# A change to a kernel

A Trainium2 kernel in raw Bass. Each change is traced through the code before it is run; then its result is given, and at the end why.

## The inputs

From the reference program:

~~~python
kernel_name = 'mk_adaln_d1_jaxref_r4_f00bca'
_drawn_inputs = setup_inputs
def setup_inputs(seed: int=0):
    np.random.seed(seed)
    _w = jnp.asarray
    def _L0_attn_setup():
        import jax, jax.numpy as jnp
        import numpy as np
        EPS = 1e-08
        def _combine(c1, c2):
            a1, b1 = c1
            a2, b2 = c2
            return (a1 * a2, a2 * b1 + b2)
        key = jax.random.key(seed)
        ks = jax.random.split(key, 5)
        B, S, D = (4, 512, 256)
        H = 2 * D
        x = jax.random.normal(ks[0], (B, S, D), dtype=jnp.float32)
        rms_scale = jnp.ones((D,), dtype=jnp.float32)
        split_scale = jax.random.uniform(ks[1], (D,), dtype=jnp.float32)
        W_K = jax.random.normal(ks[2], (D, H), dtype=jnp.float32) * D ** (-0.5)
        W_ugg = jax.random.normal(ks[3], (D, 3 * H), dtype=jnp.float32) * D ** (-0.5)
        W_out = jax.random.normal(ks[4], (H, D), dtype=jnp.float32) * H ** (-0.5)
        return {'x': x, 'rms_scale': rms_scale, 'split_scale': split_scale, 'W_K': W_K, 'W_ugg': W_ugg, 'W_out': W_out}
    _L0_attn_in = _L0_attn_setup()
    def _L0_ffn_setup():
        import jax, jax.numpy as jnp
        import numpy as np
        N_EMBED = 256
        FFN_HIDDEN = 1024
        NUM_EXPERTS = 8
        TOP_K = 2
        key = jax.random.key(seed)
        ks = jax.random.split(key, 8)
        d, f, E = (N_EMBED, FFN_HIDDEN, NUM_EXPERTS)
        s_d = 1.0 / np.sqrt(d)
        s_f = 1.0 / np.sqrt(f)
        return {'x': jax.random.normal(ks[0], (2, 512, d), dtype=jnp.float32), 'Wg': jax.random.uniform(ks[1], (d, E), jnp.float32, -s_d, s_d), 'bg': jax.random.uniform(ks[2], (E,), jnp.float32, -s_d, s_d), 'W1': jax.random.uniform(ks[3], (E, d, f), jnp.float32, -s_d, s_d), 'b1': jax.random.uniform(ks[4], (E, f), jnp.float32, -s_d, s_d), 'W2': jax.random.uniform(ks[5], (E, f, d), jnp.float32, -s_f, s_f), 'b2': jax.random.uniform(ks[6], (E, d), jnp.float32, -s_f, s_f)}
    _L0_ffn_in = _L0_ffn_setup()
    _L0_c = _w((lambda *s: np.random.randn(*s).astype(np.float32) * 0.05)(4, 256))
    _L0_wmod = _w((lambda *s: np.random.randn(*s).astype(np.float32) * 0.05)(256, 6 * 256) * 256 ** (-0.5))
    _d = {'L0_attn_x': _L0_attn_in['x'], 'L0_attn_rms_scale': _L0_attn_in['rms_scale'], 'L0_attn_split_scale': _L0_attn_in['split_scale'], 'L0_attn_W_K': _L0_attn_in['W_K'], 'L0_attn_W_ugg': _L0_attn_in['W_ugg'], 'L0_attn_W_out': _L0_attn_in['W_out'], 'L0_ffn_Wg': _L0_ffn_in['Wg'], 'L0_ffn_bg': _L0_ffn_in['bg'], 'L0_ffn_W1': _L0_ffn_in['W1'], 'L0_ffn_b1': _L0_ffn_in['b1'], 'L0_ffn_W2': _L0_ffn_in['W2'], 'L0_ffn_b2': _L0_ffn_in['b2'], 'L0_c': _L0_c, 'L0_wmod': _L0_wmod}
    _x0 = _d['L0_attn_x']
    _d['L0_attn_x'] = jax.random.normal(jax.random.fold_in(jax.random.key(seed), 1), (4, 1024, 256), dtype=_x0.dtype)
    del _x0
    return _d
def setup_inputs(seed=0):
    import zlib
    import numpy as np
    out = dict(_drawn_inputs(seed))
    spreads = {'L0_attn_rms_scale': (1.0, 0.6)}
    factors = {'L0_attn_split_scale': 4.433,
     'L0_attn_W_K': 8.0,
     'L0_ffn_bg': 8.0,
     'L0_ffn_b1': 25.42,
     'L0_ffn_b2': 8.0}
    for name, (base, spread) in spreads.items():
        noise = np.random.default_rng([zlib.crc32(name.encode()), seed]).standard_normal(out[name].shape)
        drawn = base * np.exp(spread * noise) if base else spread * noise
        out[name] = jnp.asarray(drawn.astype(out[name].dtype))
    for name, factor in factors.items():
        out[name] = (out[name] * factor).astype(out[name].dtype)
    return out
~~~

## The kernel

This version passes the check below. Parts that the changes do not touch are left out, as marked.

~~~python
from contextlib import ExitStack
import concourse.bass as bass
from concourse import mybir
F32 = mybir.dt.float32
F32R = mybir.dt.float32r
BF16 = mybir.dt.bfloat16
I32 = mybir.dt.int32
ALU = mybir.AluOpType
ACT = mybir.ActivationFunctionType
AX = mybir.AxisListType.X
D = 256
H = 512
E = 8
FF = 1024
NF = FF // 128
T = 512
TE = 256
MW = 8
DW = D + MW
NG = 8
NB = 4
TOK = NG * T
CAP = TOK
MAGIC = 0x5F3759DF
NE0, NE = 5, 7
SPARE = E * CAP + E * 256
SENT = 16 * 8
KINDS = (("k_ready", 0), ("in_gated", 2), ("scanned", 1), ("o_gated", 3))
X_LOADED = ("x_loaded0", "x_loaded1", "x_loaded2")
SEMAPHORES = (
    "x_loaded0", "x_loaded1", "x_loaded2", "wk_loaded", "wugg_loaded", "wout_loaded", "wmod_loaded", "wmod2_loaded",
    "vec_loaded", "gate_loaded", "b2_loaded0", "b2_loaded1", "const_made", "iota_made", "vec_turned", "vec_copied", "c_sigmoid",
    "c_silu", "scale_made", "mod_made", "mod0_copied", "mod_copied", "mod_guarded", "mod_written", "mod_loaded0",
    "mod_loaded1", "mod_loaded2", "zero_made", "pads_zeroed", "w_high", "w_low", "wout_gated",
    "x_stats", "x_scaled", "h_ready", "h_squared", "rms_ready", "xn_ready", "xn_turned", "xn_high", "xn_low",
    "hx_ready", "main_done", "in_gated", "k_ready", "out_gated", "u_gated", "w_ready", "scanned",
    "o_gated", "projected", "x2_ready", "x2_stored0", "x2_stored1",
    "x2_summed", "x2_mean", "x2_squared", "x2_stats", "x2_scaled", "x2_scaled_last", "h2_ready", "h2_ready_last", "h2_turned", "h2t_copied", "logits_done",
    "chosen", "ranked", "ranks_read", "places_ready", "sent0", "sent4", "sent5", "sent6", "counted", "first_bound", "second_bound",
# ... lines 40 to 46 stand in the diff
    x_rows = x.rearrange("b s d -> (b s) d")
    out_rows = out.rearrange("b s d -> (b s) d")
    Xd = nc.dram_tensor("disp_x", (SPARE + 128, DW), F32, kind="Internal").ap()
    Xm = Xd.rearrange("r (q c) -> (r q) c", c=MW)
    modd = nc.dram_tensor("mod_rows", (NB, 6 * D), F32, kind="Internal").ap()
    def rows(t, g):
        return t[g * T:(g + 1) * T, :].rearrange("(j p) d -> p j d", p=128)
    with ExitStack() as ctx:
        def sb(stack, name, shape, dt=F32):
            return stack.enter_context(nc.sbuf_tensor(name, shape, dt))
        h2all = sb(ctx, "h2all", [128, 4 * NG, DW])
        wraw0 = sb(ctx, "wraw", [128, 4096])
        mb = sb(ctx, "mb", [128, 3, 6 * D])
        x2b = sb(ctx, "x2b", [128, 2, 4, D])
        ident = sb(ctx, "ident", [128, 128])
        upper = sb(ctx, "upper", [128, 128], BF16)
        ones = sb(ctx, "ones", [128, 128], BF16)
        zcol = sb(ctx, "zcol", [128, 1])
        vrow = sb(ctx, "vrow", [76, 128])
        vT = sb(ctx, "vT", [128, 76])
        sv = sb(ctx, "sv", [128, 2])
        sgc = sb(ctx, "sgc", [128, 8])
        scT = sb(ctx, "scT", [128, 2, NB])
        wg = sb(ctx, "wg", [128, 2, E])
        bgb = sb(ctx, "bgb", [128, E])
        ioi = sb(ctx, "ioi", [128, 210], I32)
        iof = sb(ctx, "iof", [128, 210])
        bst = sb(ctx, "bst", [128, 2, 4, 6])
        mv = sb(ctx, "mv", [128, 2, 4, 2])
        nt = sb(ctx, "nt", [128, 8, 4])
        rsn = sb(ctx, "rsn", [128, 2, 2, 4])
        ss = sb(ctx, "ss", [128, 2, 4])
        rin = sb(ctx, "rin", [128, 2, 4])
        rsn2 = sb(ctx, "rsn2", [128, 2, 2, 4])
        sm2 = sb(ctx, "sm2", [128, 3, 4])
        Lg = sb(ctx, "Lg", [128, 4, E])
        mx1 = sb(ctx, "mx1", [128, 4])
        mx2 = sb(ctx, "mx2", [128, 4])
        rt = sb(ctx, "rt", [128, 4, 4, E])
        rmin = sb(ctx, "rmin", [128, 4])
        sel = sb(ctx, "sel", [128, 2, 4, E])
        selb = sb(ctx, "selb", [128, 4, E], BF16)
        csum = sb(ctx, "csum", [128, E], BF16)
        pos = sb(ctx, "pos", [128, 2, 4 * NG], I32)
        exw = sb(ctx, "exw", [128, 4, E + 1])
        sgw = sb(ctx, "sgw", [128, 4, E + 1])
        wsum = sb(ctx, "wsum", [128, 2, 4])
        prem = sb(ctx, "prem", [128, 2, MW])
        prex = sb(ctx, "prex", [128, 4, 2, E])
        prei = sb(ctx, "prei", [128, 2, E], I32)
        nf = sb(ctx, "nf", [128, 2, E])
# ... lines 98 to 111 left out
        yb = [ctx.enter_context(nc.psum_tensor(f"yb{i}", [128, 512], F32)) for i in range(2)]
# ... lines 113 to 122 left out
        SH, SL = [None, None], [None, None]
# ... lines 124 to 134 left out
        SH[0] = sb(ctx, "SH0", [128, 4096], F32R)
        SL[0] = sb(ctx, "SL0", [128, 4096], F32R)
# ... lines 137 to 155 left out
        SH[1] = sb(ctx, "SH1", [128, 4096], F32R)
        SL[1] = sb(ctx, "SL1", [128, 4096], F32R)
        hl = sb(ctx, "hl", [128, NF, TE], F32R)
        hh = sb(ctx, "hh", [128, NF, TE], F32R)
        ysb = sb(ctx, "ysb", [128, 2, D])
        ytmp = sb(ctx, "ytmp", [128, 2, D])
# ... lines 162 to 179 left out
        S = {name: ctx.enter_context(nc.semaphore("s_" + name)) for name in SEMAPHORES}
# ... lines 181 to 184 left out
        def bc(ap, j):
            return ap.unsqueeze(1).to_broadcast([128, j, ap.shape[-1]])
# ... lines 187 to 222 left out
        def split_high(e, n, q):
# ... lines 224 to 227 left out
            if q < 4 and n >= 2:
                e.tensor_copy(SH[n % 2][:, r], wraw[n % 2][:, r]).then_inc(done, 1)
            else:
                e.activation(SH[n % 2][:, r], wraw[n % 2][:, r], ACT.Copy).then_inc(done, 1)
        def split_low(e, n, q):
            r = slice(q * 512, (q + 1) * 512)
            e.wait_ge(S["split_high1" if q < 4 else "split_high2"], 4 * n + q % 4 + 1)
            e.tensor_tensor(SL[n % 2][:, r], wraw[n % 2][:, r], SH[n % 2][:, r].bitcast(F32), ALU.subtract)\
# ... lines 236 to 260 left out
        def counter(e, engine, names):
            now = dict.fromkeys(names, 0)
            rl = {}
            def grow(name, by):
                if rl:
                    e.reg_add(rl[name], rl[name], by)
                else:
                    now[name] += by
            def due(name, by=0):
                if by:
                    grow(name, by)
                if rl:
                    e.wait_ge(S[name], rl[name])
                    if engine in ("pool", "sp"):
                        e.sem_inc(S["tick_" + engine], 1)
                elif now[name]:
                    e.wait_ge(S[name], now[name])
            def to_registers():
                for name in names:
                    r = e.alloc_register(f"{engine}_{name}")
                    e.reg_mov(r, now[name])
                    rl[name] = r
            return due, grow, to_registers
# ... lines 284 to 287 left out
        def sp_program(e):
# ... lines 289 to 292 left out
            def load_w2(n):
                raw = wraw[n % 2]
                e.dma_start(raw[:, 2048:4096].rearrange("p (c n) -> p c n", c=NF),
# ... lines 296 to 348 left out
            due, grow, to_registers = counter(e, "sp", ("rows_turned", "meta_copied"))
# ... lines 350 to 379 left out
            for i in range(1, NE):
                e.reg_alu(r_pos, r_pos, r_end, ALU.min)
                due("rows_turned", 1)
# ... lines 383 to 412 left out
            to_registers()
            for n in range(E):
# ... lines 415 to 419 left out
                def tile(first, parts):
                    due("rows_turned", 1)
                    due("meta_copied", 1)
                    load(n)
                    if first and n + 2 < E:
# ... lines 425 to 431 left out
            due("rows_turned", 1)
# ... lines 433 to 435 left out
        def pool_program(e):
# ... lines 437 to 485 left out
            def ln1_modulate(g):
# ... lines 487 to 493 left out
                link(e, e.tensor_tensor(hg, hg, bc(mod(b, 1), 4), ALU.mult), "pool_own")
                if g >= 2:
                    beside(g - 2, 2)
                e.tensor_tensor(hg, hg, bc(mod(b, 0), 4), ALU.add).then_inc(S["h_ready"], 1)
            def gate_wout(b):
# ... lines 499 to 501 left out
                e.tensor_tensor(wog[b % 2][:, :, :], wo[:, :, :], bc(mod(b, 2), 4), ALU.mult)\
                    .then_inc(S["wout_gated"], 1)
            def gate_h(g):
# ... lines 505 to 509 left out
                link(e, e.tensor_tensor(hg, hg, bc(mod(b, 2), 4), ALU.mult), "pool_own")
                e.tensor_tensor(hg, hg, xb[g % 3][:, :, :], ALU.add).then_inc(S["hx_ready"], 1)
            def ln2_modulate(g):
# ... lines 513 to 515 left out
                link(e, e.tensor_tensor(hv, hv, bc(mod(b, 4), 4), ALU.mult), "pool_own")
                if g + 1 < NG - 1:
                    beside(g + 1, 3)
                e.tensor_tensor(hv, hv, bc(mod(b, 3), 4), ALU.add).then_inc(S["h2_ready"], 1)
            def ln2_modulate_half(half):
# ... lines 521 to 524 left out
                link(e, e.tensor_tensor(hv, hv, bc(mod(b, 4), 2), ALU.mult), "pool_own")
                e.tensor_tensor(hv, hv, bc(mod(b, 3), 2), ALU.add).then_inc(S["h2_ready_last"], 1)
# ... lines 527 to 541 left out
                gate_h(g)
                if g == 1:
                    token_columns()
                if g >= 3:
                    send(g - 3, 1)
                beside(g, 1)
                if g == NG - 1:
                    split_low(e, 0, 4)
                    split_low(e, 0, 5)
                if g + 2 < NG:
                    ln1_modulate(g + 2)
                if g >= 1:
                    ln2_modulate(g - 1)
                if g % 2 == 1 and g + 1 < NG:
                    gate_wout(g // 2 + 1)
                if g == 2:
                    e.wait_ge(S["pad_places"], 1)
                    e.wait_ge(S["pads_zeroed"], 16 * (E + 2))
                    pads_put(e, 0)
                if g >= 2:
                    send(g - 2, 0)
            g = NG - 1
            send(g - 2, 1)
            due, grow, to_registers = counter(e, "pool", ("y_ready", "meta_copied", "y_sent0", "y_sent1", "gb_loaded"))
            def gather():
                due("meta_copied", 1)
                for j in range(2):
                    e.indirect_dma_start(out=gbr[:, j, :], out_offset=None, in_=modd.rearrange("b (n d) -> (b n) d", d=D),
                                         in_offset=bass.IndirectOffsetOnAxis(ap=xm[:, j, 5:6].bitcast(I32), axis=0))\
                        .then_inc(S["gb_loaded"], 16)
            def add(j):
                e.indirect_dma_start(out=out_rows, out_offset=bass.IndirectOffsetOnAxis(ap=tokb[:, j:j + 1], axis=0),
                                     in_=ysb[:, j, :], in_offset=None, compute_op=ALU.add)\
                    .then_inc(S["y_sent1" if j else "y_sent0"], 16)
            def add_first():
                due("y_ready", 1)
                due("y_sent0")
                due("y_sent1")
                add(0)
            def add_second():
                due("y_sent0", 16)
                add(1)
                grow("y_sent1", 16)
            e.wait_ge(S["main_done"], 16 * (NG - 1))
            gather()
            for i in range(NE):
                if i == 0:
                    e.wait_ge(S["x2_stored0"], 16 * (NG // 2))
                    e.wait_ge(S["x2_stored1"], 16 * (NG // 2))
                if i in (2, 3):
                    send(g - 1, i - 2)
# ... lines 593 to 604 stand in the diff
            e.reg_load(r_few, few[0:1, 0:1])
            with e.If_ne(r_few, 0):
                for n in range(1, E):
                    pads_put(e, n)
                e.wait_ge(S["pads_sent1"], 32 * (E - 1))
            e.sem_inc(S["pads_done"], 1)
            e.wait_ge(S["counts_ready"], 2)
            ks = counts_of(e)
            to_registers()
            for n in range(E):
                def tile(first, parts):
                    if first and n + 1 < E:
                        e.wait_ge(S["split_low1"], 4 * (n + 2))
                        e.wait_ge(S["split_low2"], 4 * (n + 1) + 1)
                        for q in range(5, 8):
                            split_low(e, n + 1, q)
# ... lines 621 to 631 stand in the diff
            due("gb_loaded", 32)
            due("y_sent0")
            due("y_sent1")
        def act_program(e):
            due, grow, to_registers = counter(e, "act", ("layer1_done", "layer2_done", "rows_turned"))
            def weights_high(part, k):
                cols = kinds_of(part)
                e.wait_ge(S[("wk_loaded", "wugg_loaded")[part]], 16)
                e.wait_ge(S["scale_made"], 1)
                e.activation(WH[:, k, cols], wat[:, k, cols], ACT.Copy, scale=sv[:, k:k + 1]).then_inc(S["w_high"], 1)
            def mod_rows(n):
                e.wait_ge(S["mod_made"], n + 3)
                e.activation(modr[:, n * 512:(n + 1) * 512], mm[n][0:NB, :], ACT.Copy).then_inc(S["mod_copied"], 1)
            def ln1_scale(g):
                e.wait_ge(S["x_stats"], g + 1)
                past(e, "x2_ready", g - 3)
                for j in range(4):
                    i = e.activation(hb[g % 4][:, j, :], xb[g % 3][:, j, :], ACT.Identity,
                                     scale=rsn[:, g % 2, 0, j:j + 1], bias=rsn[:, g % 2, 1, j:j + 1])
                i.then_inc(S["x_scaled"], 1)
            def ln1_square(g):
                e.wait_ge(S["h_ready"], g + 1)
                past(e, "rms_ready", g - 1)
                past(e, "h_squared", g)
                for j in range(4):
                    i = e.activation(sqj[:, j, :], hb[g % 4][:, j, :], ACT.Square, accum_out=ss[:, g % 2, j:j + 1])
                i.then_inc(S["h_squared"], 1)
            def ln1_xn(g):
                e.wait_ge(S["rms_ready"], g + 1)
                past(e, "xn_turned", 2 * g)
                for j in range(4):
                    i = e.activation(xnb[:, j, :], hb[g % 4][:, j, :], ACT.Copy, scale=rin[:, g % 2, j:j + 1])
                i.then_inc(S["xn_ready"], 1)
            def xn_high(g):
                for k in range(2):
                    e.wait_ge(S["xn_turned"], 2 * g + k + 1)
                    past(e, "main_done", 16 * (g - 1))
                    e.activation(xh[g % 2][:, k, :], tp[k][:, :], ACT.Copy).then_inc(S["xn_high"], 1)
            def gates_in(g, hc):
                n = 4 * g + hc
                past(e, "scanned", n - 3)
                past(e, "k_ready", n - 3)
                link(e, e.activation(kb[:, hc, 0:1], kb[:, hc, T:T + 1] if g % 2 else zcol[:, :], ACT.Copy), "act_own")
                e.wait_ge(S["main_done"], 4 * n + 1)
                e.activation(kb[:, hc, 1:T + 1], mm[0][:, :], ACT.Sigmoid).then_inc(S["k_ready"], 1)
                e.wait_ge(S["main_done"], 4 * n + 2)
                past(e, "u_gated", n - 1)
                e.activation(sgi[:, n % 2, :], mm[1][:, :], ACT.Sigmoid).then_inc(S["in_gated"], 1)
            def gate_out(g, hc):
                n = 4 * g + hc
                e.wait_ge(S["main_done"], 4 * n + 4)
# ... lines 683 to 724 left out
            def high_rows():
                due("rows_turned", 1)
                e.activation(fh[:, :, :], rowsT, ACT.Copy).then_inc(S["rows_high"], 1)
# ... lines 728 to 791 left out
            def gelu(n, f, parts):
                c_ = slice(0, 128 * parts)
                due("layer1_done", 1)
                due("layer2_done", 1)
                bias = vT[:, n * NF + f:n * NF + f + 1]
                e.activation(hh[:, f, c_], mm[f % 4][:, c_], ACT.Gelu_apprx_tanh, bias=bias)
                e.activation(mm[f % 4][:, c_], mm[f % 4][:, c_], ACT.Gelu_apprx_tanh, bias=bias)\
                    .then_inc(S["gelu_done"], 1)
# ... lines 800 to 804 left out
            for i in range(NE):
                for f in range(NF):
# ... lines 807 to 834 left out
            to_registers()
            for n in range(E):
                def tile(first, parts):
                    for f in range(NF):
                        gelu(n, f, parts)
                        if first and n + 1 < E and f >= 4:
# ... lines 841 to 845 left out
        def pe_program(e):
            due, grow, to_registers = counter(e, "pe", ("hidden_low", "y_taken", "rows_loaded", "rows_low"))
            def main_part(g, hc, part):
# ... lines 849 to 854 left out
                for q in range(2 * part, 2 * part + 2):
# ... lines 856 to 858 left out
                    for k in range(2):
                        for t, (a, b) in enumerate(((WH, xh), (WH, xl), (WL, xh))):
# ... lines 861 to 875 left out
            def project(g, hc):
# ... lines 877 to 881 left out
                for j in range(4):
                    i = e.matmul(yb[j // 2][:, (j % 2) * D:(j % 2 + 1) * D], og[:, n % 2, j * 128:(j + 1) * 128],
                                 wog[(g // 2) % 2][:, hc, :], start=(hc == 0 and j % 2 == 0), stop=(hc == 3),
                                 skip_group_check=True)
# ... lines 886 to 902 left out
                for k in range(2):
                    for j in range(2):
                        i = e.transpose(tp[1][:, k * 256 + j * 128:k * 256 + (j + 1) * 128],
                                        h2all[:, 4 * g + 2 * half + j, k * 128:(k + 1) * 128], ident[:, :])
                i.then_inc(S["h2_turned"], 1)
            def logits(g):
                e.wait_ge(S["h2t_copied"], 2 * g + 2)
                e.wait_ge(S["gate_loaded"], 32)
                o = at_logits(g)
                for j in range(4):
                    for k in range(2):
                        i = e.matmul(o[:, j * E:(j + 1) * E], h2T[:, k, j * 128:(j + 1) * 128], wg[:, k, :],
                                     start=(k == 0), stop=(k == 1))
                i.then_inc(S["logits_done"], 1)
            def rank(g):
                e.wait_ge(S["chosen"], g + 1)
                past(e, "counted", g)
                e.wait_ge(S["const_made"], 7)
                flat = selb[:, :, :].rearrange("p j e -> p (j e)")
                o = at_places(g)
                e.matmul(o, upper[:, :], flat, start=True, stop=False, skip_group_check=True)
                for q in range(1, 4):
                    e.matmul(o[:, E * q:4 * E], ones[:, :], flat[:, 0:E * (4 - q)], start=False, stop=False,
                             skip_group_check=True)
                i = e.matmul(o, ones[:, :], bc(csum[:, :], 4), start=False, stop=True, skip_group_check=True)
                if g in (NG - 3, NG - 2):
                    i = e.matmul(at_base(g), ones[:, :], csum[:, :], start=True, stop=True, skip_group_check=True)
                if g == NG - 1:
                    for j in range(4):
                        e.matmul(at_totals(), ones[:, :], selb[:, j, :], start=(j == 0), stop=False, skip_group_check=True)
                    i = e.matmul(at_totals(), ones[:, :], csum[:, :], start=False, stop=True, skip_group_check=True)
                i.then_inc(S["ranked"], 1)
            def turn():
                due("rows_loaded", 32)
                for k in range(2):
                    for j in range(2):
                        i = e.transpose(rowsT[:, k, j * 128:(j + 1) * 128], xin[:, j, k * 128:(k + 1) * 128], ident[:, :])
                i.then_inc(S["rows_turned"], 1)
            def layer1(n, f):
                w1h, w1l = (t[n % 2][:, 0:2048].rearrange("p (c n) -> p c n", c=2) for t in (SH, SL))
                if f >= 4:
                    due("hidden_low", 1)
                for k in range(2):
                    for t, (a, b) in enumerate(((w1h, fh), (w1h, fl), (w1l, fh))):
                        i = e.matmul(mm[f % 4][:, 0:TE], a[:, k, f * 128:(f + 1) * 128], b[:, k, :],
                                     start=(k == 0 and t == 0), stop=(k == 1 and t == 2))
                i.then_inc(S["layer1_done"], 1)
            def layer2(n, f, parts):
                w2h, w2l = (t[n % 2][:, 2048:4096].rearrange("p (c n) -> p c n", c=NF) for t in (SH, SL))
                if f >= 4:
# ... lines 953 to 962 stand in the diff
            e.wait_ge(S["c_silu"], 1)
            e.wait_ge(S["wmod_loaded"], 16)
            for to, c0 in ((mm[3], D), (yb[0], 0)):
                for k in range(2):
                    i = e.matmul(to[:, 0:D], scT[:, k, 0:1].to_broadcast([128, 128]), wmod_sb[:, k, c0:c0 + D],
                                 start=(k == 0), stop=(k == 1))
                i.then_inc(S["mod_made"], 1)
            for n in range(3):
                if n == 1:
                    e.wait_ge(S["wmod2_loaded"], 16)
                for k in range(2):
                    i = e.matmul(mm[n][0:NB, :], scT[:, k, :], wmod_sb[:, k, n * 512:(n + 1) * 512],
                                 start=(k == 0), stop=(k == 1))
                i.then_inc(S["mod_made"], 1)
            turn_xn(0)
            for g in range(NG):
                last = g == NG - 1
                main_part(g, 0, 0)
                if g >= 2:
                    turn_h2(g - 2)
                main_part(g, 0, 1)
                if g >= 1:
                    project(g - 1, 3)
                if g >= 2:
                    logits(g - 2)
                main(g, 1)
                project(g, 0)
                if g >= 2:
                    rank(g - 2)
                main(g, 2)
                project(g, 1)
                main_part(g, 3, 0)
                if last:
                    e.wait_ge(S["ranks_read"], NG - 2)
                    turn()
                else:
                    turn_xn(g + 1)
                main_part(g, 3, 1)
                project(g, 2)
                if last:
                    turn_h2_half(g - 1, 0)
            g = NG - 1
            e.sem_inc(S["layer2_done"], NF)
            e.wait_ge(S["split_low1"], 4)
            for i in range(NE):
                n = early(i)
                if i == NE0:
                    split_done(e, 1)
                due("rows_low", 1)
                for f in range(NF):
                    if i == 0 and f < 4:
                        emptied, _ = KINDS[f]
                        e.wait_ge(S[emptied], 4 * NG)
                    layer1(n, f)
                    if i == 0 and f == 1:
                        turn_h2_half(g - 1, 1)
                        project(g, 3)
                    if i == 0 and f == 3:
                        logits(g - 1)
                    if i == 0 and f == 4:
                        e.wait_ge(S["split_low2"], 4)
                        e.wait_ge(S["x2_ready"], NG)
                    if i == 1 and f == 1:
                        rank(g - 1)
                    if i == 1 and f == 6:
                        turn_h2_half(g, 0)
                    if i == 2 and f == 0:
                        turn_h2_half(g, 1)
                    if i == 2 and f == 2:
                        logits(g)
                    if i == 3 and f == 0:
                        rank(g)
                    if f >= 4:
                        if f == 4 and i:
                            due("y_taken", 1)
# ... lines 1038 to 1045 stand in the diff
            for n in range(E):
                if n:
                    split_done(e, n)
                def tile(first, parts):
                    due("rows_low", 1)
                    lag = 4 if parts == 2 else 6
                    for f in range(NF):
                        layer1(n, f)
                        if f == lag:
                            due("y_taken", 1)
                        if f >= lag:
# ... lines 1057 to 1069 stand in the diff
                yield from lk(e, e.tensor_scalar(y.bitcast(I32), a.bitcast(I32), -1, MAGIC, ALU.mult, ALU.add), "dve_a")
                for _ in range(3):
                    yield from lk(e, e.tensor_tensor(a, y, y, ALU.mult), "dve_a")
                    yield from lk(e, e.scalar_tensor_tensor(a, a, -0.5, v, ALU.mult, ALU.mult), "dve_a")
                    yield from lk(e, e.scalar_tensor_tensor(y, a, 1.5, y, ALU.add, ALU.mult), "dve_a")
            def moments(src, q, y, free, free_n, ready):
                for j in range(4):
                    i = e.bn_stats(bst[:, q, j, :], src[:, j, :])
                yield from lk(e, i, "dve_a")
                for j in range(4):
                    i = e.bn_aggr(mv[:, q, j, :], bst[:, q, j, :])
                yield from lk(e, i, "dve_a")
                v, a = nt[:, 2 * q, :], nt[:, 2 * q + 1, :]
                yield from lk(e, e.tensor_scalar(v, mv[:, q, :, 1], 1e-5, None, ALU.add), "dve_a")
                past(e, free, free_n)
                yield from rsqrt(v, y[:, 0, :], a)
                e.scalar_tensor_tensor(y[:, 1, :], mv[:, q, :, 0], -1.0, y[:, 0, :], ALU.mult, ALU.mult)\
                    .then_inc(S[ready], 1)
            def ln1_stats(g):
                e.wait_ge(S[X_LOADED[g % 3]], 16 * (g // 3 + 1))
                yield from moments(xb[g % 3][:, :, :], 0, rsn[:, g % 2, :, :], "x_scaled", g - 1, "x_stats")
            def ln1_norm(g):
                e.wait_ge(S["h_squared"], g + 1)
                v, y, a, d = (nt[:, q, :] for q in range(4, 8))
                yield from lk(e, e.tensor_scalar(v, ss[:, g % 2, :], 1.0 / D, 1e-34, ALU.mult, ALU.max), "dve_a")
                yield from rsqrt(v, y, a)
                yield from lk(e, e.tensor_tensor(d, v, y, ALU.mult), "dve_a")
                yield from lk(e, e.tensor_scalar(d, d, 1e-8, None, ALU.add), "dve_a")
                past(e, "xn_ready", g - 1)
                e.reciprocal(rin[:, g % 2, :], d).then_inc(S["rms_ready"], 1)
            def weights_low(part, k):
                cols = kinds_of(part)
                e.wait_ge(S["w_high"], 2 * part + k + 1)
                e.scalar_tensor_tensor(WL[:, k, cols], wat[:, k, cols], sv[:, k:k + 1], WH[:, k, cols].bitcast(F32),
                                       ALU.mult, ALU.subtract).then_inc(S["w_low"], 1)
            def mod_guards():
                def guard(n, t, name):
                    m = modr[:, n * D:(n + 1) * D]
                    yield from lk(e, e.scalar_tensor_tensor(t, m, -1.0, m, ALU.mult, ALU.max), name)
                    yield from lk(e, e.tensor_scalar(m, m, 0.0, 2.0, ALU.is_ge, ALU.mult), name)
                    yield from lk(e, e.tensor_scalar(t, t, 0.25, None, ALU.max), name)
                    yield from lk(e, e.scalar_tensor_tensor(m, m, -1.0, t, ALU.add, ALU.mult), name)
                e.wait_ge(S["mod_copied"], 3)
                for n in (1, 4):
                    m = modr[:, n * D:(n + 1) * D]
                    e.tensor_scalar(m, m, 1.0, None, ALU.add)
                weave(guard(2, mtmp[:, 0, :], "dve_a"), guard(5, mtmp[:, 1, :], "dve_b"))
                e.sem_inc(S["mod_guarded"], 1)
            def xn_low(g):
                for k in range(2):
                    e.wait_ge(S["xn_high"], 2 * g + k + 1)
                    e.tensor_tensor(xl[g % 2][:, k, :], tp[k][:, :], xh[g % 2][:, k, :].bitcast(F32), ALU.subtract)\
                        .then_inc(S["xn_low"], 1)
            def low_rows():
                due("rows_high", 1)
                e.tensor_tensor(fl[:, :, :], rowsT, fh[:, :, :].bitcast(F32), ALU.subtract).then_inc(S["rows_low"], 1)
# ... lines 1126 to 1146 left out
            def add_y(g):
# ... lines 1148 to 1153 left out
                for j in range(4):
                    i = e.scalar_tensor_tensor(x2b[:, g % 2, j, :], hb[g % 4][:, j, :], 1.0,
                                               yb[j // 2][:, (j % 2) * D:(j % 2 + 1) * D], ALU.mult, ALU.subtract,
# ... lines 1157 to 1168 left out
            def top2(g):
# ... lines 1170 to 1174 left out
                def first(src, mx, to):
# ... lines 1176 to 1179 left out
                yield from lk(e, e.tensor_tensor(Lg[:, :, :], at_logits(g).rearrange("p (j e) -> p j e", j=4),
                                                 bc(bgb[:, :], 4), ALU.add), "dve_b")
                yield from lk(e, e.tensor_reduce(m1, Lg[:, :, :], AX, ALU.max), "dve_b")
                yield from first(Lg[:, :, :], m1, sel1)
                yield from lk(e, e.scalar_tensor_tensor(rt[:, 1, :, :], sel1, -3e38, Lg[:, :, :], ALU.mult, ALU.add), "dve_b")
                yield from lk(e, e.tensor_reduce(m2, rt[:, 1, :, :], AX, ALU.max), "dve_b")
                yield from first(rt[:, 1, :, :], m2, sel2)
# ... lines 1187 to 1262 left out
            def pads_where():
                a, x_, v = (prex[:, q, :, :] for q in (0, 2, 3))
                link(e, e.tensor_tensor(a, ebase[:, 0:2, :], bc(nf[:, 0, :], 2), ALU.add), "dve_a")
# ... lines 1266 to 1275 left out
            def tile_counts():
# ... lines 1277 to 1279 left out
                yield from lk(e, e.tensor_tensor(nf[:, :, 0:2], nf[:, :, 0:2], bc(less[:, :], 2), ALU.subtract), "dve_a")
# ... lines 1281 to 1292 left out
            e.tensor_copy(mb[:, 0, 0:D], yb[0][:, 0:D]).then_inc(S["mod0_copied"], 1)
            e.wait_ge(S["mod0_copied"], 2)
            e.wait_ge(S["x_scaled"], 1)
            link(e, e.tensor_tensor(hb[0][:, :, :], hb[0][:, :, :], bc(mod(0, 1), 4), ALU.mult), "dve_a")
            e.tensor_tensor(hb[0][:, :, :], hb[0][:, :, :], bc(mod(0, 0), 4), ALU.add).then_inc(S["h_ready"], 1)
# ... lines 1298 to 1307 left out
                elif g + 2 < NG:
                    weave(ln1_stats(g + 2), ln1_norm(g + 1))
                elif g + 1 < NG:
                    weave(ln1_norm(g + 1))
                else:
                    e.wait_ge(S["x2_ready"], NG - 2)
                    for q in range(4):
                        split_low(e, 0, q)
                recur(g, 0)
                if g >= 1:
                    add_y(g - 1)
                if g >= 2:
                    weave(top2(g - 2))
                recur(g, 1)
                if g == 0:
                    weave(ln1_norm(1), ln1_stats(2))
                weave(*([ln2_stats(g - 1)] if g >= 1 else []), *([place(g - 2), gate_weights(g - 2)] if g >= 2 else []))
                if g == 2:
                    pads()
                recur(g, 2)
                if g + 1 < NG:
                    xn_low(g + 1)
                else:
                    e.wait_ge(S["xn_turned"], 2 * NG)
                    for q in range(6, 8):
                        split_low(e, 0, q)
                    low_rows()
                    columns()
                recur(g, 3)
            a, b, c_ = (wsl[:, q, :, :] for q in range(3))
            at = xm[:, :, 2:4]
            def mark(ins):
                ins.then_inc(S["dve_d"], 1)
            def hidden(f, parts):
                w_ = slice(0, 128 * parts)
                due("gelu_done", 1)
                e.tensor_tensor(hl[:, f, w_], mm[f % 4][:, w_], hh[:, f, w_].bitcast(F32), ALU.subtract)\
                    .then_inc(S["hidden_low"], 1)
            def row_weights(f, end, following):
                if f in range(1, 6):
                    due("dve_d", 1)
                if f == 0:
                    mark(e.tensor_tensor(a, at, nom[:, :].unsqueeze(2).to_broadcast([128, 2, 2]), ALU.is_ge))
                if f == 1:
                    mark(e.scalar_tensor_tensor(b, at, end, a, ALU.is_lt, ALU.mult))
                if f == 2:
                    mark(e.tensor_tensor(c_, b, xm[:, :, 0:2], ALU.mult))
                if f == 3:
                    mark(e.tensor_reduce(wB[:, :], c_, AX, ALU.add))
                if f == 4:
                    mark(following())
# ... lines 1359 to 1369 stand in the diff
                    due("dve_d", 1)
                    e.scalar_tensor_tensor(ysb[:, j, :], ytmp[:, j, :], wB[:, j:j + 1], gbr[:, j, :],
                                           ALU.mult, ALU.mult).then_inc(S["y_ready"], 1)
            g = NG - 1
            grow("layer2_done", NF)
            mark(e.tensor_tensor(nom[:, :], nom0, bounds[:, 0:1].to_broadcast([128, 2]), ALU.add))
            due("dve_d", 1)
            e.wait_ge(S["main_done"], 16 * NG)
            e.wait_ge(S["b2_loaded0"], 16)
            choice, spread, second = top2(g - 1), ln2_stats(g), top2(g)
            places, shares = place(g - 1), gate_weights(g - 1)
            last_places, last_shares, totals, loops = place(g), gate_weights(g), counts(), tile_counts()
            for i in range(NE):
                if i == NE0:
                    e.wait_ge(S["b2_loaded1"], 16)
                q = i + 1 if i < NE0 else i + 2
                following = NE0 if i == NE - 1 else q + 1 if i == NE0 - 1 else q
                for f in range(NF):
                    hidden(f, 2)
                    row_weights(f, bounds[:, q:q + 1], lambda: e.tensor_tensor(
                        nom[:, :], nom0, bounds[:, following:following + 1].to_broadcast([128, 2]), ALU.add))
                    if i == 0 and f == 1:
                        add_y(g)
                    if i == 0 and f in (3, 4):
                        some(3, choice)
                    if i == 0 and f >= 5:
                        some(2, choice, spread)
                    if i == 1 and f == 0:
                        weave(spread)
                    if i == 1 and f >= 2:
                        some(2, places)
                        some(1, shares)
                    if i == 2 and f == 0:
                        weave(places, shares)
                    if i == 2 and f in (1, 2):
                        split_low(e, 1, f + 3)
                    if i == 2 and f >= 3:
                        some(3, second)
                    if i == 3 and f in range(1, 7):
                        some(2, last_places)
                        some(1, last_shares)
                    if i == 3 and f == 7:
                        weave(last_places, last_shares, totals)
                    if i == 4 and f < 6:
                        split_low(e, 1, f if f < 4 else f + 2)
                    if i == 4 and f == 6:
                        pads_where()
                    if i == 5 and f < 5:
                        some(2, loops)
                    if i == 5 and f == 5:
                        weave(loops)
                due("dve_d", 1)
# ... lines 1422 to 1431 left out
            to_registers()
            for n in range(E):
                if n == 1:
                    mark(e.tensor_tensor(nom[:, :], nom0, bounds[:, 8:9].to_broadcast([128, 2]), ALU.add))
                    due("dve_d", 1)
                elif n:
                    mark(e.tensor_scalar(nom[:, :], nom0, float(n * CAP), None, ALU.add))
                    due("dve_d", 1)
                def tile(first, parts):
                    for f in range(NF):
                        hidden(f, parts)
                        row_weights(f, float((n + 1) * CAP), lambda: e.tensor_scalar(nom[:, :], nom[:, :], float(TE), None, ALU.add))
                        if first and n + 1 < E:
# ... lines 1445 to 1448 left out
                    due("dve_d", 1)
# ... lines 1450 to 1452 left out
                    result(b2b[:, n, :] if n else b2e[:, :], parts, False)
# ... lines 1454 to 1488 left out
~~~

## The check

Each version is built for the chip and then run in the instruction-level simulator with its race detector on. The run must end, and the outputs must be finite and agree with the reference within bounds. A version can fail by a data race, a semaphore race, a deadlock, NaN or inf, wrong values, a read of memory that it has not written, or a refusal by the build. The simulator fills memory that was never written with NaN and refuses most reads of bytes that still belong to an earlier tile.

## Change 1, to the kernel above

~~~diff
--- before.py
+++ after.py
@@ -40,7 +40,7 @@
     "total_counted", "counts_ready", "gate_diff", "gate_sigmoid", "weights_ready", "pad_places", "pads_sent0",
     "pads_sent1", "few_ready", "pads_done", "meta_made", "meta_copied", "gb_loaded", "tick_pool", "tick_sp",
     "raw_loaded0", "raw_loaded1", "split_high1", "split_high2", "split_low1", "split_low2", "rows_loaded",
-    "rows_turned", "rows_high", "rows_low", "layer1_done", "gelu_done", "hidden_low", "layer2_done", "y_taken",
+    "rows_turned", "rows_high", "rows_low", "layer1_done", "gelu_done", "hidden_low", "layer2_done", "block_done", "y_taken",
     "y_ready", "y_sent0", "y_sent1", "dve_a", "dve_b", "dve_c", "dve_d", "act_own", "pool_own",
 )
 def build(nc, x, rms, split, W_K, W_ugg, W_out, Wg, bg, W1, b1, W2, b2, c, wmod, out):
@@ -593,12 +593,12 @@
                 if i in (4, 5):
                     send(g, i - 4)
                 add_first()
+                due("y_ready", 1)
+                add_second()
                 if i == 0:
                     ln2_modulate_half(0)
                     ln2_modulate_half(1)
-                due("y_ready", 1)
                 gather()
-                add_second()
             e.wait_ge(S["pad_places"], 2)
             e.wait_ge(S["few_ready"], 1)
             r_few = e.alloc_register("pool_few")
@@ -621,11 +621,10 @@
                     add_first()
                     if parts == 2:
                         due("y_ready", 1)
-                    gather()
-                    if parts == 2:
                         add_second()
                     else:
                         grow("y_sent0", 16)
+                    gather()
                 if n:
                     tile(True, 2)
                 more_tiles(e, ks, n, tile)
@@ -953,10 +952,22 @@
                     due("hidden_low", 1)
                 for j in range(parts):
                     for t, (a, b) in enumerate(((hh, w2h), (hh, w2l), (hl, w2h))):
-                        i = e.matmul(yb[0][:, j * D:(j + 1) * D], a[:, f, j * 128:(j + 1) * 128], b[:, f, :],
-                                     start=(f == 0 and j == 0 and t == 0), stop=(f == NF - 1 and t == 2),
-                                     skip_group_check=True)
+                        i = e.matmul(yb[j][:, 0:D], a[:, f, j * 128:(j + 1) * 128], b[:, f, :],
+                                     start=(f == 0 and t == 0), stop=(f == NF - 1 and t == 2))
                 i.then_inc(S["layer2_done"], 1)
+            def layer2_end(n, first, parts):
+                w2h, w2l = (t[n % 2][:, 2048:4096].rearrange("p (c n) -> p c n", c=NF) for t in (SH, SL))
+                for j in range(parts):
+                    for f in range(first, NF):
+                        if j == 0:
+                            due("hidden_low", 1)
+                        for t, (a, b) in enumerate(((hh, w2h), (hh, w2l), (hl, w2h))):
+                            i = e.matmul(yb[j][:, 0:D], a[:, f, j * 128:(j + 1) * 128], b[:, f, :],
+                                         start=False, stop=(f == NF - 1 and t == 2))
+                        if j == parts - 1:
+                            i.then_inc(S["layer2_done"], 1)
+                    if j == 0 and parts == 2:
+                        i.then_inc(S["block_done"], 1)
             e.wait_ge(S["const_made"], 6)
             e.wait_ge(S["vec_loaded"], 64)
             e.transpose(tp[0][:, 0:76], vrow[:, :], ident[0:76, 0:76]).then_inc(S["vec_turned"], 1)
@@ -1038,8 +1049,7 @@
                         layer2(n, f - 4, 2)
                 layer2(n, NF - 4, 2)
                 turn()
-                for f in range(NF - 3, NF):
-                    layer2(n, f, 2)
+                layer2_end(n, NF - 3, 2)
             e.wait_ge(S["counts_ready"], 2)
             ks = counts_of(e)
             to_registers()
@@ -1057,13 +1067,12 @@
                             layer2(n, f - lag, parts)
                     layer2(n, NF - lag, parts)
                     turn()
-                    for f in range(NF - lag + 1, NF):
-                        layer2(n, f, parts)
+                    layer2_end(n, NF - lag + 1, parts)
                 if n:
                     tile(True, 2)
                 more_tiles(e, ks, n, tile)
         def dve_program(e):
-            due, grow, to_registers = counter(e, "dve", ("gelu_done", "rows_high", "layer2_done", "y_taken", "y_sent0", "y_sent1",
+            due, grow, to_registers = counter(e, "dve", ("gelu_done", "rows_high", "layer2_done", "block_done", "y_taken", "y_sent0", "y_sent1",
                                                          "rows_loaded", "gb_loaded", "dve_d"))
             def rsqrt(v, y, a):
                 yield from lk(e, e.tensor_scalar(a.bitcast(I32), v.bitcast(I32), 1, None, ALU.logical_shift_right), "dve_a")
@@ -1359,11 +1368,18 @@
                 if f == 5:
                     mark(e.tensor_reduce(tokn[:, :], xm[:, :, 4].bitcast(I32).unsqueeze(2), AX, ALU.max))
             def result(b2row, parts, fresh):
-                due("layer2_done", NF)
-                e.tensor_tensor(ytmp[:, 0:parts, :], yb[0][:, 0:parts * D].rearrange("p (j d) -> p j d", j=parts),
-                                bc(b2row, parts), ALU.add).then_inc(S["y_taken"], 1)
-                due("y_taken", 1)
                 for j in range(parts):
+                    if j == 0 and parts == 2:
+                        due("block_done", 1)
+                    else:
+                        due("layer2_done", NF)
+                    i = e.tensor_tensor(ytmp[:, j, :], yb[j][:, 0:D], b2row, ALU.add)
+                    if j == parts - 1:
+                        i.then_inc(S["y_taken"], 1)
+                        due("y_taken", 1)
+                    else:
+                        mark(i)
+                        due("dve_d", 1)
                     if not fresh:
                         due("y_sent1" if j else "y_sent0", 16)
                     mark(e.tensor_reduce(tokb[:, j:j + 1], tokn[:, j:j + 1].unsqueeze(2), AX, ALU.max))
~~~

### Trace

1. Hunks in order.
 - SEMAPHORES gains `block_done`.
 - Pool early loop: the second `due("y_ready", 1)` and `add_second()` move ahead of `ln2_modulate_half` and `gather()`.
 - Pool late tile: `gather()` moves after the second add.
 - PE `layer2`: block j goes to `yb[j][:, 0:D]`, with its own start, and `skip_group_check` is dropped.
 - PE gains `layer2_end(n, first, parts)`, which runs j outermost over f = first..7. It touches `hidden_low`, `layer2_done` and `block_done`.
 - PE early loop: `layer2_end(n, NF - 3, 2)` replaces a loop of `layer2`.
 - PE late tile: `layer2_end(n, NF - lag + 1, parts)` replaces a loop of `layer2`.
 - DVE: `block_done` joins the counter, and `result` runs per block with `ytmp[:, j, :]`.

2. Pool order, early loop. Does holding `ln2_modulate_half` behind the second `y_ready` at i = 0 form a cycle? Both y_ready increments of i = 0 come from the DVE's `result` at the end of trip 0. In that trip the DVE runs `add_y(g)`, `choice` and part of `spread`, and `spread` is ln2_stats. The halves feed `h2_ready_last`, used by the PE in `turn_h2_half(g, 0)` at i = 1, f = 6, after the layer 2 work of i = 0. The printed lines show no dependence from i = 0's result back to the halves. `add_second` waits `due("y_sent0", 16)`, which only needs the DMA of `add(0)`. No cycle shows.

3. Pool `gather()` after `add_second`. gather overwrites `gbr`, read by the DVE at both j. Both y_ready waits precede it in early trips and in parts == 2 tiles; a parts == 1 tile reads only j = 0 and `add_first` waited for that. The order is at least as strict as before.

4. PSUM placement. Block 0 occupies yb[0] columns 0:256 and block 1 occupies yb[1] columns 0:256. Each is its own bank, 128 × 512 fp32. Per the Trainium skill's PSUM page, first_mm clears the written bits of its whole bank; with separate banks, start at f = 0, t = 0 for each j is right. Is yb[1] still being read by `add_y(NG-1)`? `e.wait_ge(S["x2_ready"], NG)` at i = 0, f = 4 precedes the first layer2, and `add_y` reads both banks before x2_ready. Whether `at_places`, `at_base` or `at_totals` lie in yb[1] late on is decided by lines left out. `logits(g - 1)` at i = 0, f = 3 comes before the x2_ready wait, so that one at least is unlikely to sit there. Open, but not shown.

5. PE write against DVE read. With parts = 2 the DVE reads yb[0] after `block_done`, while the PE writes yb[1]. Different banks, so the collision rule on the PSUM page is not met. The increment sits on the last j = 0 matmul, and the TensorE page says matmuls complete in program order, so it covers all of block 0. The next tile's block 0 waits `due("y_taken", 1)`, which is posted by the last block's read; the earlier read has `mark(i)` and a `dve_d` wait before it. Closed.

6. `layer2_done` count. For parts = 2, lag 4: layer2 covers f = 0..3 inside the loop, then f = 4, so 5 increments; layer2_end runs f = 5, 6, 7 and increments at j = 1 only, 3 more. Total 8 = NF, as `due("layer2_done", NF)` wants. Does ACT overwrite `hh[:, 5]` early? Its increment comes on j = 1, after j = 0 has read f = 5. Closed. For parts = 1, lag 6: f = 0, 1 in the loop, f = 2, then f = 3..7, 3 + 5 = 8. Good. `block_done` is posted and waited only for parts = 2, one each.

7. `hidden_low` count, parts = 2. The DVE's `hidden` increments it 8 times a tile. PE waits: `layer1` has `if f >= 4: due("hidden_low", 1)`, 4 of them; `layer2` has the same guard, so f = 4 adds one; layer2_end does it for f = 5, 6, 7 at j = 0, adding three. 4 + 1 + 3 = 8. Balanced on all early trips and on two-block tiles.

8. `hidden_low` count, parts = 1. `lag = 4 if parts == 2 else 6`. layer1 at f = 4..7 grows the target by 4. layer2 runs f = 0 and 1 (at loop f = 6, 7) and then `layer2(n, NF - lag, parts)`, f = 2; the guard `f >= 4` adds none. Then `layer2_end(n, 3, 1)`: f = 3, 4, 5, 6, 7, and its lines are `if j == 0: due("hidden_low", 1)`, with no f >= 4 test. That is 5. Total 9 waits against 8 increments. The removed loop called `layer2(n, f, parts)` for f = 3..7 and waited only at f = 4..7, total 8.

9. Can the ninth be met? Let the count before the tile be B. Within layer2_end the targets are B+5 at f = 3, B+6 at f = 4, B+7 at f = 5, B+8 at f = 6, B+9 at f = 7. `due` does `grow`, a register add, then `wait_ge(S[name], rl[name])`. The DVE raises this tile's count only to B+8. The next increment is the next tile's `hidden(0)`, which waits `gelu_done`, which waits `layer1_done` from the PE's next layer1; that stands behind the blocked wait on the PE's queue. The DVE meanwhile stands in `result` at `due("layer2_done", NF)`, with 7 of 8 increments posted. So PE and DVE wait for each other.

10. Does a one-block tile run? `more_tiles` is left out, but `tile(first, parts)`, the lag of 6 and the Pool's `else: grow("y_sent0", 16)` exist for it, and `ks` carries runtime counts. 4096 tokens choosing two of 8 experts give about 8192 rows of data-dependent counts. A tail of at most 128 rows in at least one expert of eight is very likely.

11. Remaining places. The DVE operands of `tensor_tensor(ytmp[:, j, :], yb[j][:, 0:D], b2row, ALU.add)` have one PSUM input, legal, and matching [128, 256] shapes. `ytmp[:, j, :]` is fenced by `y_taken` or `dve_d` before its use, and no row of it is read unwritten. One extra semaphore is added; the printed list stays well below 256.

12. Weighing. The balance of `hidden_low` breaks on the first single-block tile, on every schedule, and nothing later on the PE can supply the ninth increment. The unseen use of yb[1] is only a possible fault. Forecast: the run hangs in the late expert loop, PE on hidden_low and DVE on layer2_done.

Verdict before the run: it deadlocks (chance of passing: 5 in 100).

### Result

The version deadlocked.

~~~text
DeadlockException: Deadlock detected!
simulate(): machine quiescent with 12 timeline(s) still parked — deadlock:
  Core 0: DVE waits for PE, PE waits for DVE.
  The program has branches, so an instruction said to be still to come may never run.
  Core 0: DVE is stuck at I-12435 (TensorTensor, kernel.py:1376): s_layer2_done (Sem204) is 87 and must be >= 88. PE I-7492 (Matmult, kernel.py:965) would add 1, but comes 2 instructions after I-7490, where PE is stuck; 168 more instructions would add to it.
  Core 0: PE is stuck at I-7490 (Matmult, kernel.py:965): s_hidden_low (Sem203) is 80 and must be >= 81. DVE I-12451 (TensorTensor, kernel.py:1353) would add 1, but comes 10 instructions after I-12435, where DVE is stuck; 167 more instructions would add to it.
  Core 0: PL is stuck at I-1809 (EventSemaphore): s_y_ready (Sem207) is 18 and must be >= 19. DVE I-12443 (TensorScalarPtr, kernel.py:1387) would add 1, but comes 5 instructions after I-12435, where DVE is stuck; 35 more instructions would add to it.
  Core 0: ACT is stuck at I-3666 (RegisterAlu, just before kernel.py:796): s_laye
~~~

## Trying a fix

Steps 8 and 9 found this: PE line 965 is in `layer2_end`, wanting `s_hidden_low` 81 with 80 posted, while DVE line 1376 wants `s_layer2_done` 88 with 87. PL's `s_y_ready` 18, seven early trips and two late tiles of two, likely places it in the third, one-block tile.

~~~diff
--- before.py
+++ after.py
@@ -960,5 +960,5 @@
                 for j in range(parts):
                     for f in range(first, NF):
-                        if j == 0:
+                        if j == 0 and f >= 4:
                             due("hidden_low", 1)
                         for t, (a, b) in enumerate(((hh, w2h), (hh, w2l), (hl, w2h))):
~~~

With `f >= 4`, a one-block tile waits four times in `layer1` and four in `layer2_end`, eight against eight. Block f = 3 needs no wait of its own, since the four `layer1` waits already cover its `hidden`. Two-block tiles start at f = 5 and are unchanged. No count is added. The remaining risk is a fault in tiles not yet reached, from lines left out; early trips and likely two late tiles already ran. Chance of passing: 90 in 100.

The patched version passed the check.

The run confirms that the guard ends the deadlock and that the version passes with every other line of the change in place; it was not run on a chip. The patch cures the fault: waits equal increments again in a one-block tile. It gives up nothing of the change, neither the block-by-block order nor the earlier second add. The printed code shows no other place to mend. The forecast's remaining risk, in left-out lines, did not show.

## Why change 1 failed

The rule comes from the code: each `due("hidden_low", 1)` raises the target by one, so a tile may make no more such calls than the eight increments that `hidden` posts. Before the change every layer 2 step went through `layer2`, whose own `if f >= 4:` kept that balance whatever f the loop started from. `layer2_end` left the guard out. The same count cannot be met on a chip either, so the kernel would hang there (not run).

The trace in hindsight. Steps 8 and 9 hold and decided it. Step 7's balance for two-block tiles is borne out by the nine such tiles that ran. Step 10 leaned on the left-out `more_tiles` and on a guess about row counts; the message bears it out, with a one-block tile as the tenth, the third of the late loop. Step 4 left open whether the left-out `at_places`, `at_base` or `at_totals` use `yb[1]`; the patched version passes with that layout, which shows that no fault comes of it in the simulator's check, but not whether they use that bank, and nothing of a chip.

To carry over. When a call guarded by f >= 4 is replaced by a new loop with its own counted wait, recount the waits against the increments for every starting f that the callers pass, here 5 for two blocks and 3 for one.
